# Transformer layer: ALiBi self-attention, context stage, top-2 mixture of experts

A Trainium2 kernel in raw Bass, and a series of changes to it. Each change is traced through the code, then its result is given.

`attention_part` runs five steps over four batches: step `s.b` does self-attention for batch `s.b` and output projection, residual and context stage for batch `s.b - 1`. Float32 operands of the projections are split into high and low `F32R` halves, and `three` adds three products of them in PSUM. The sync and GpSimd queues copy slices of `qT` and `kT` into the two slots of `QS` and `KS`, and `XR` carries one batch from its load through the residual and `cross` to the store into `x2_dram`. The engines run separate streams ordered against one another by counted semaphores such as `wk_ready`, `wk_free`, `stack_in`, `sc_ready` and `x2_out`, with `Tick` keeping some of the expected counts. Later parts route tokens to two of eight experts, run the experts over slot tiles and combine the results.

## The inputs

The reference program's inputs, by name, type and shape:

~~~text
x: float32 [4, 512, 512]
ctx_512: float32 [4, 512, 128]
mask_SxS2_bk1: bool [512, 512]
mask_BxS2_bf0: bool [4, 512]
L0_attn_W_qkv: float32 [512, 1536]
L0_attn_W_o: float32 [512, 512]
L0_xattn_Wq: float32 [128, 128]
L0_xattn_bq: float32 [128]
L0_xattn_Wk: float32 [128, 128]
L0_xattn_bk: float32 [128]
L0_ffn_rms_weight: float32 [512]
L0_ffn_router_w: float32 [512, 8]
L0_ffn_w_gate: float32 [8, 512, 256]
L0_ffn_w_up: float32 [8, 512, 256]
L0_ffn_w_down: float32 [8, 256, 512]
L0_ffn_sw_gate: float32 [512, 256]
L0_ffn_sw_up: float32 [512, 256]
L0_ffn_sw_down: float32 [256, 512]
~~~

## The kernel

This version passes the check below. Parts that the changes do not touch are left out, as marked.

~~~python
from contextlib import ExitStack
import numpy as np
import concourse.bass as bass
from concourse import mybir
F32 = mybir.dt.float32
F32R = mybir.dt.float32r
BF16 = mybir.dt.bfloat16
U8 = mybir.dt.uint8
ALU = mybir.AluOpType
ACT = mybir.ActivationFunctionType
AX_X = mybir.AxisListType.X
P = 128
B, S, D = 4, 512, 512
HEADS, HD = 16, 32
CTX = 128
NT = S // P
KT = D // P
GROUPS = 4
HPG = HEADS // GROUPS
E, FF = 8, 256
FT = FF // P
TILES = B * NT
TOP = 2
SLOT_TILES = (TOP * TILES * P + E * (P - 1)) // P
LN_EPS, RMS_EPS = 1e-5, 1e-6
ATT_SCALE = HD ** -0.5
X_SCALE = CTX ** -0.5
MASK = -1.5e38
LEAST = -1.0e37
MASKED = -1e30
ROW_ALIBI, ROW_MAX, ROW_END = 3 * HD, 3 * HD + 4, 3 * HD + 6
SM_PIECES = [(0, 0, 4), (1, 0, 2), (1, 2, 2)] + [(q, j, 1) for q in (2, 3) for j in range(HPG)]
N_SM = len(SM_PIECES) + 1
ST_PIECES = ((0,), (1, 3), (2,))
N_ST = len(ST_PIECES) * HPG
P_AT = {0: 0, 1: 512, 3: 896, 2: 1024}
N_V, N_WO, N_CTX, N_PROJ, N_XT = NT, NT, 4, 2, NT
WK_START = N_XT + N_PROJ
WK_BEFORE = N_WO + N_CTX + GROUPS
WK_PER = N_V + GROUPS * N_PROJ + N_XT + WK_BEFORE
HI_PER = GROUPS * N_PROJ + N_XT
STACK_SP, STACK_POOL = 3 * HPG, 3 * HPG
def alibi_rows():
# ... lines 44 to 52 left out
    return q, k
def raw(ap):
    return ap.bitcast(F32)
class Tick:
    def __init__(self, base=0):
        self.base, self.n = base, 0
    def up(self, k=1):
        self.n += k
        return self.base + self.n
    def now(self):
        return self.base + self.n
def nth(s, g):
    return s.b * (GROUPS // 2) + g // 2 + 1
# ... lines 66 to 73 left out
    def turns(self, g):
        return self.main and not self.last and g == GROUPS - 1
def over_batches(eng, body):
    body(Step(0, first=True))
    with eng.Fori(1, B - 1) as b:
        body(Step(b))
    body(Step(B - 1, last=True))
    body(Step(B, tail=True))
def attention_part(nc, io, x2_dram):
    with ExitStack() as st:
        sb = lambda name, shape, dt=F32: st.enter_context(nc.sbuf_tensor(name, shape, dt))
        banks = lambda name: [st.enter_context(nc.psum_tensor(f"{name}{i}", [P, 512], F32)) for i in range(2)]
        sem = lambda name: st.enter_context(nc.semaphore(name))
        pair = lambda name, shape: [sb(f"{name}_{p}", shape, F32R) for p in ("hi", "lo")]
        Wqk, Wv, Wo = pair("Wqk", [P, KT, 2 * D]), pair("Wv", [P, KT, D]), pair("Wo", [P, KT, D])
        XT = pair("XT", [P, KT, S])
        QS, KS = sb("QS", [P, 2, HPG, S], F32R), sb("KS", [P, 2, HPG, S], F32R)
        qT, kT = pair("qT", [P, S]), pair("kT", [P, S])
        V = sb("V", [P, NT, HEADS // 2, 3 * HD])
        PT = sb("PT", [P, 2, 1280])
        Yf, Sf = sb("Yf", [P, S]), sb("Sf", [P, S])
        Y = pair("Y", [P, GROUPS, S])
        NM = sb("NM", [P, HPG * NT])
        MT = pair("MT", [HPG * NT, P])
        XN = sb("XN", [P, 2, D])
        XL, XR = sb("XL", [P, NT, D]), sb("XR", [P, NT, D])
        Z, SC, AK = sb("Z", [P, D]), sb("SC", [P, D]), sb("AK", [P, D], BF16)
        CX = Z[:].rearrange("p (t c) -> p t c", t=NT)
        ctxT, qpT, kpT = sb("ctxT", [P, S]), sb("qpT", [P, S]), sb("kpT", [P, S])
        XW, XWT, bqk = sb("XW", [P, 2, P]), sb("XWT", [P, 2, P]), sb("bqk", [P, 2])
        AM, KM = sb("AM", [P, NT, S], BF16), sb("KM", [P, B, S], BF16)
        ident, identb = sb("ident", [P, P]), sb("identb", [P, P], BF16)
        causal, causalT = sb("causal", [P, P], BF16), sb("causalT", [P, P], BF16)
        stats = sb("stats", [P, NT, 6])
        mv1, rs1 = sb("mv1", [P, NT, 2]), sb("rs1", [P, NT])
        mv2, rs2 = sb("mv2", [P, NT, 2]), sb("rs2", [P, NT])
        mhalf = sb("mhalf", [P, NT])
        idle = sb("idle", [P, 2])
        col = sb("col", [P, 4])
        W_STAGE = [PT[:, :, :].rearrange("p a n -> p (a n)"), V[:, :, :, :].rearrange("p t m n -> p (t m n)")]
        AM_U8 = Yf[:].bitcast(U8).rearrange("p (t s) -> p t s", t=NT)
        KM_U8 = Sf[:].bitcast(U8).rearrange("p (t s) -> p t s", t=B)
        SM, ST, O, WK = banks("SM"), banks("ST"), banks("O"), banks("WK")
        xl_in, xr_in, x2_out = sem("xl_in"), sem("xr_in"), sem("x2_out")
        x2_ready = sem("x2_ready")
        w_in = [sem(f"w_in{k}") for k in range(2)]
        am_in, km_in, xw_in = sem("am_in"), sem("km_in"), sem("xw_in")
        ctx_in = sem("ctx_in")
        alibi_in = [sem(f"alibi_in{i}") for i in range(2)]
        stack_in, stack_in2 = [[sem(f"stack_in_{q}{i}") for i in range(2)] for q in ("sp", "pool")]
        mrow_in = [sem(f"mrow_in{i}") for i in range(2)]
        pool_c = sem("pool_c")
        pool_s = sem("pool_s")
        ones_ready = sem("ones_ready")
        stat1, rs1_ready = sem("stat1"), sem("rs1_ready")
        stat2, rs2_ready = sem("stat2"), sem("rs2_ready")
        ak_ready = sem("ak_ready")
        w_hi, w_lo = sem("w_hi"), sem("w_lo")
        mask_ready = sem("mask_ready")
        xn_ready = sem("xn_ready")
        wk_ready, wk_free = sem("wk_ready"), sem("wk_free")
# ... lines 135 to 143 left out
        def _(sp):
            def tiles(dram, b):
                return dram[bass.ds(b, 1)].rearrange("o (t p) d -> p (o t) d", p=P)
            wv = io["wqkv"].rearrange("(k p) n -> k p n", p=P)
            wov = io["wo"].rearrange("(k p) n -> k p n", p=P)
            sp.dma_start(XL[:], tiles(io["x"], 0)).then_inc(xl_in, 16)
            for k in range(KT):
                if k >= 2:
                    sp.wait_ge(w_hi, 2 * (k - 1))
                    sp.wait_ge(w_lo, 2 * (k - 1))
                sp.dma_start(W_STAGE[k % 2][:, 0:3 * D], wv[k]).then_inc(w_in[k % 2], 16)
                sp.dma_start(W_STAGE[k % 2][:, 3 * D:4 * D], wov[k]).then_inc(w_in[k % 2], 16)
            sp.dma_start(AM_U8, io["am"].rearrange("(t p) s -> p t s", p=P)).then_inc(am_in, 16)
            for b in range(B):
                sp.dma_start(KM_U8[:, b, :], io["km"][b:b + 1, :].broadcast_to([P, S])).then_inc(km_in, 16)
            sp.dma_start(XW[:, 0, :], io["xwq"]).then_inc(xw_in, 16)
            sp.dma_start(XW[:, 1, :], io["xwk"]).then_inc(xw_in, 16)
            sp.dma_start(bqk[:, 0:1], io["xbq"].rearrange("(p a) -> p a", a=1)).then_inc(xw_in, 16)
            sp.dma_start(bqk[:, 1:2], io["xbk"].rearrange("(p a) -> p a", a=1)).then_inc(xw_in, 16)
            def stack(wk_done, slot):
                sp.wait_ge(wk_free, wk_done)
                for j in range(HPG):
                    r = slice(HD * j, HD * j + HD)
                    sp.dma_start(raw(QS[0:HD, slot, j, :]), raw(qT[0][r, :])).then_inc(stack_in[slot], 16)
                    sp.dma_start(raw(QS[HD:2 * HD, slot, j, :]), raw(qT[0][r, :])).then_inc(stack_in[slot], 16)
                    sp.dma_start(raw(KS[0:HD, slot, j, :]), raw(kT[0][r, :])).then_inc(stack_in[slot], 16)
            stack(WK_START, 0)
            def body(s):
                wk = Tick(s.wk_base)
                for g in range(GROUPS):
                    u = s.b * GROUPS + g
                    if g == 0:
                        if s.main:
                            wk.up(N_V)
                        if s.main and not s.last:
                            sp.wait_ge(xn_ready, (s.b + 1) * NT)
                            sp.dma_start(XL[:], tiles(io["x"], s.b + 1)).then_inc(xl_in, 16)
                        if s.before:
                            sp.wait_ge(wk_free, s.wk_base)
                            sp.dma_start(CX, tiles(io["ctx"], s.b - 1)).then_inc(ctx_in, 16)
                            sp.wait_ge(x2_out, (s.b - 1) * 16)
                            sp.dma_start(XR[:], tiles(io["x"], s.b - 1)).then_inc(xr_in, 16)
                            wk.up(N_WO + N_CTX)
                    if s.turns(g):
                        wk.up(N_XT)
                    if s.projects(g):
                        wk.up(N_PROJ)
                        stack(wk.now(), (g + 1) % 2)
                    if s.main:
                        sp.wait_ge(sm_free, (u + 1) * N_SM)
                        for i in range(2):
                            sp.dma_start(raw(QS[ROW_MAX + i:ROW_MAX + i + 1, g % 2, :, :]).rearrange(
                                "o j (q n) -> o (j q) n", q=NT), raw(MT[i][:, :])).then_inc(mrow_in[g % 2], 16)
                    if s.before:
                        wk.up()
                if s.before:
                    sp.wait_ge(x2_ready, s.b * NT)
                    sp.dma_start(tiles(x2_dram, s.b - 1), XR[:]).then_inc(x2_out, 16)
            over_batches(sp, body)
            sp.wait_ge(x2_out, B * 16)
        @block.gpsimd
        def _(pool):
            nc.gpsimd.memset(ident[:], 0.0).then_inc(pool_c, 1)
            nc.gpsimd.memset(identb[:], 0.0).then_inc(pool_c, 1)
            nc.gpsimd.memset(causal[:], 0.0).then_inc(pool_c, 1)
            nc.gpsimd.memset(causalT[:], 0.0).then_inc(pool_c, 1)
            nc.gpsimd.memset(mhalf[:], -0.5).then_inc(pool_c, 1)
            pool.wait_ge(pool_c, 5)
            for m in (ident, identb):
# ... lines 213 to 222 left out
            def pause():
                if paused.n or not isinstance(paused.base, int) or paused.base:
                    pool.wait_ge(pool_s, paused.now())
                nc.gpsimd.tensor_tensor(idle[:, 0:1], mhalf[:, 0:1], mhalf[:, 0:1], ALU.mult).then_inc(pool_s, 1)
                paused.up()
            paused = Tick(0)
            def stack(wk_done, slot, heads):
                pool.wait_ge(wk_free, wk_done)
                pause()
                pool.dma_start(QS[ROW_ALIBI:ROW_MAX, slot, :, :], io["alq"][:, heads, :]).then_inc(alibi_in[slot], 16)
                pool.dma_start(KS[ROW_ALIBI:ROW_END, slot, :, :], io["alk"][:, heads, :]).then_inc(alibi_in[slot], 16)
                for j in range(HPG):
                    r = slice(HD * j, HD * j + HD)
                    pool.dma_start(raw(QS[2 * HD:3 * HD, slot, j, :]), raw(qT[1][r, :])).then_inc(stack_in2[slot], 16)
                    pool.dma_start(raw(KS[HD:2 * HD, slot, j, :]), raw(kT[1][r, :])).then_inc(stack_in2[slot], 16)
                    pool.dma_start(raw(KS[2 * HD:3 * HD, slot, j, :]), raw(kT[0][r, :])).then_inc(stack_in2[slot], 16)
            stack(WK_START, 0, slice(0, HPG))
            first_pauses, pauses = 1 + GROUPS, 2 * GROUPS
            pool.wait_ge(w_hi, 2 * KT)
            pool.wait_ge(w_lo, 2 * KT)
            nc.gpsimd.memset(V[:, :, :, HD:2 * HD], 1.0).then_inc(ones_ready, 1)
            def body(s):
                nonlocal paused
                if not s.first:
                    paused = Tick(first_pauses + (s.b - 1) * pauses - (1 if s.tail else 0))
                wk = Tick(s.wk_base)
                for g in range(GROUPS):
                    u = s.b * GROUPS + g
                    if g == 0 and s.main:
                        wk.up(N_V)
                    if g == 0 and s.before:
                        wk.up(N_WO + N_CTX)
                        pool.wait_ge(stat2, s.b)
                        nc.gpsimd.tensor_tensor(rs2[:], rs2[:], mhalf[:], ALU.pow).then_inc(rs2_ready, 1)
                    if s.before:
                        if g == 0:
                            pool.wait_ge(mask_ready, 1 + B)
                        pool.wait_ge(sc_ready, (s.b - 1) * NT + g)
                        pause()
                        nc.gpsimd.tensor_tensor(AK[:].rearrange("p (o s) -> p o s", o=1), AM[:, g:g + 1, :],
                                                KM[:, bass.ds(s.b - 1, 1), :], ALU.add).then_inc(ak_ready, 1)
                    if s.turns(g):
                        wk.up(N_XT)
                    if s.projects(g):
                        wk.up(N_PROJ)
                        h = HPG * ((g + 1) % GROUPS)
                        stack(wk.now(), (g + 1) % 2, slice(h, h + HPG))
                    if s.before:
                        wk.up()
                    if g == 1 and s.main and not s.last:
                        rsqrt1(s.b + 1)
            over_batches(pool, body)
        @block.tensor
        def _(pe):
            def three(out, pairs):
                terms = [t for (ah, al), (bh, bl) in pairs for t in ((ah, bh), (ah, bl), (al, bh))]
                for i, (a, b) in enumerate(terms):
                    ins = nc.tensor.matmul(out, a, b, start=(i == 0), stop=(i == len(terms) - 1))
                return ins
            def item(wk, free=True):
                n = wk.up()
                if free:
                    pe.wait_ge(wk_free, n - 2)
                return WK[(wk.n - 1) % 2]
# ... lines 287 to 301 left out
            def row_maxima(s, g, u):
                pe.wait_ge(stack_in[g % 2], nth(s, g) * STACK_SP * 16)
                pe.wait_ge(stack_in2[g % 2], nth(s, g) * STACK_POOL * 16)
                pe.wait_ge(alibi_in[g % 2], nth(s, g) * 2 * 16)
# ... lines 306 to 355 left out
            def body(s):
                wk = Tick(s.wk_base)
                for g in range(GROUPS):
# ... lines 359 to 364 left out
                            three(bank[:], [((XT[0][:, k, c], XT[1][:, k, c]), (Wv[0][:, k, :], Wv[1][:, k, :]))
                                            for k in range(KT)]).then_inc(wk_ready, 1)
                    if g == 0 and s.before:
                        pe.wait_ge(y_done, s.b * GROUPS)
                        for t in range(NT):
                            bank, c = item(wk), slice(t * P, (t + 1) * P)
                            three(bank[:], [((Y[0][:, k, c], Y[1][:, k, c]), (Wo[0][:, k, :], Wo[1][:, k, :]))
                                            for k in range(GROUPS)]).then_inc(wk_ready, 1)
                        bank = item(wk)
                        pe.wait_ge(xw_in, 4 * 16)
                        for i in range(2):
                            ins = nc.tensor.transpose(bank[:, i * P:(i + 1) * P], XW[:, i, :], ident[:])
                        ins.then_inc(wk_ready, 1)
                        bank = item(wk)
                        pe.wait_ge(ctx_in, s.b * 16)
                        for t in range(NT):
                            ins = nc.tensor.transpose(bank[:, t * P:(t + 1) * P], CX[:, t, :], ident[:])
                        ins.then_inc(wk_ready, 1)
                        pe.wait_ge(wk_free, wk.now())
# ... lines 384 to 406 left out
        def _(act):
# ... lines 408 to 413 left out
            def hi_x(wk):
                for t in range(NT):
                    act.wait_ge(wk_ready, wk.up())
                    nc.scalar.activation(XT[0][:, :, t * P:(t + 1) * P], WK[(wk.n - 1) % 2][:].rearrange(
                        "p (k n) -> p k n", k=KT), ACT.Copy).then_inc(hi_ready, 1)
            def hi_qk(wk, s=None, g=0):
                for i, (dst, scale) in enumerate(((qT[0], ATT_SCALE), (kT[0], 1.0))):
                    act.wait_ge(wk_ready, wk.up())
                    if i == 0 and s:
                        act.wait_ge(stack_in[g % 2], nth(s, g) * STACK_SP * 16)
                        act.wait_ge(stack_in2[g % 2], nth(s, g) * STACK_POOL * 16)
                    nc.scalar.activation(dst[:], WK[(wk.n - 1) % 2][:], ACT.Copy, scale=scale).then_inc(hi_ready, 1)
# ... lines 426 to 437 left out
                    nc.scalar.activation(PT[:, j % 2, at:at + w], ST[m % 2][:, 0:w], ACT.Exp).then_inc(p_ready, 1)
            def outputs(s, g, u, j):
                i, bank = u * HPG + j, O[j % 2]
                act.wait_ge(o_ready, i + 1)
                if j == 0 and not (s.first and g == 0):
                    act.wait_ge(y_done, u)
                r, odd = slice(j * HD, (j + 1) * HD), j % 2
                lower, upper = bank[0:HD, :], bank[HD:2 * HD, :]
                if s.first and g == 0 and j == 0:
                    act.wait_ge(mask_ready, 1 + B)
                nc.scalar.activation(Yf[r, :], upper if odd else lower, ACT.Copy)
                nc.scalar.activation(Sf[r, :], lower if odd else upper, ACT.Copy).then_inc(o_free, 1)
            def body(s):
                wk = Tick(s.wk_base)
                for g in range(GROUPS):
                    u = s.b * GROUPS + g
                    if g == 0 and s.main:
                        wk.up(N_V)
                    if g == 0 and s.before:
                        wk.up(N_WO + N_CTX)
                    if s.turns(g):
                        hi_x(wk)
                    if s.projects(g):
                        hi_qk(wk, s, g)
                    if s.before:
                        wk.up()
                        act.wait_ge(nm_ready, (s.b - 1) * NT + g + 1)
                        nc.scalar.activation(SC[:], SC[:], ACT.Exp, bias=col[:, 1:2], accum_out=col[:, 2:3]).then_inc(ex_ready, 1)
                    if s.main:
                        exps(s, g, u, 0)
                        exps(s, g, u, 1)
                        for j in range(2, HPG):
                            outputs(s, g, u, j - 2)
                            exps(s, g, u, j)
                        outputs(s, g, u, HPG - 2)
                        outputs(s, g, u, HPG - 1)
            over_batches(act, body)
        @block.vector
        def _(dve):
            d = Tick(0)
            def pause():
                nc.vector.memset(idle[:, 1:2], 0.0)
            def statistics(b):
# ... lines 481 to 487 left out
                dve.wait_ge(dv, d.up(NT))
                nc.vector.tensor_scalar(rs1[:], mv1[:, :, 1], LN_EPS, None, ALU.add).then_inc(stat1, 1)
            def normalise(b, t):
                nc.vector.tensor_scalar(XN[:, t % 2, :], XL[:, t, :], mv1[:, t, 0:1], rs1[:, t:t + 1],
                                        ALU.subtract, ALU.mult).then_inc(xn_ready, 1)
            def lo_x(wk, hi, b):
                dve.wait_ge(rs1_ready, b + 1)
# ... lines 495 to 504 left out
            def lo_qk(wk, hi):
                for i, (pr, scale) in enumerate(((qT, ATT_SCALE), (kT, 1.0))):
                    dve.wait_ge(wk_ready, wk.up())
                    dve.wait_ge(hi_ready, hi.up())
                    nc.vector.scalar_tensor_tensor(out=pr[1][:], in0=WK[(wk.n - 1) % 2][:], scalar=scale,
                                                   in1=pr[0][:].bitcast(F32), op0=ALU.mult,
                                                   op1=ALU.subtract).then_inc(wk_free, 1)
            statistics(0)
            for k in range(KT):
                dve.wait_ge(w_hi, 3 * (k + 1))
                w = W_STAGE[k % 2]
                for n, (pr, c) in enumerate(((Wqk, slice(0, 2 * D)), (Wv, slice(2 * D, 3 * D)), (Wo, slice(3 * D, 4 * D)))):
                    ins = nc.vector.tensor_tensor(pr[1][:, k, :], w[:, c], pr[0][:, k, :].bitcast(F32), ALU.subtract)
                    if n:
                        ins.then_inc(w_lo, 1)
            wk, hi = Tick(0), Tick(0)
            lo_x(wk, hi, 0)
            lo_qk(wk, hi)
            dve.wait_ge(am_in, 16)
            nc.vector.tensor_scalar(AM[:], AM_U8, MASK, None, ALU.mult).then_inc(mask_ready, 1)
            dve.wait_ge(km_in, 16 * B)
            for b in range(B):
                nc.vector.tensor_scalar(KM[:, b, :], KM_U8[:, b, :], MASK, None, ALU.mult).then_inc(mask_ready, 1)
            def maxima(s, g, u):
                for i, (q, j0, nj) in enumerate(SM_PIECES):
                    dve.wait_ge(sm_ready, u * N_SM + i + 1)
                    w = (q + 1) * P
                    c = slice(j0 * NT + q, (j0 + nj - 1) * NT + q + 1, NT)
                    nc.vector.tensor_reduce(NM[:, c], SM[i % 2][:, 0:nj * w].rearrange("p (j n) -> p j n", j=nj), AX_X,
# ... lines 534 to 545 left out
            def finish_unit(u, g):
                dve.wait_ge(o_free, (u + 1) * HPG)
                nc.vector.reciprocal(Sf[:], Sf[:]).then_inc(dv, 1)
                dve.wait_ge(dv, d.up())
                nc.vector.tensor_tensor(Yf[:], Yf[:], Sf[:], ALU.mult).then_inc(dv, 1)
                dve.wait_ge(dv, d.up())
                nc.vector.tensor_copy(Y[0][:, g, :], Yf[:]).then_inc(dv, 1)
                dve.wait_ge(dv, d.up())
                nc.vector.tensor_tensor(Y[1][:, g, :], Yf[:], Y[0][:, g, :].bitcast(F32), ALU.subtract).then_inc(y_done, 1)
            def residual(wk, b):
# ... lines 556 to 567 left out
                dve.wait_ge(dv, d.up(NT))
                nc.vector.tensor_scalar(rs2[:], mv2[:, :, 1], LN_EPS, None, ALU.add).then_inc(stat2, 1)
            def context(wk):
                dve.wait_ge(wk_ready, wk.up())
# ... lines 572 to 574 left out
                for i, dst in enumerate((qpT, kpT)):
                    dve.wait_ge(wk_ready, wk.up())
                    nc.vector.tensor_scalar(dst[:], WK[(wk.n - 1) % 2][:], bqk[:, i:i + 1], None, ALU.add).then_inc(wk_free, 1)
            def cross(wk, b, g):
                if g == 0:
                    dve.wait_ge(rs2_ready, b + 1)
                tile = XR[:, g, :]
                nc.vector.tensor_scalar(Z[:], tile, mv2[:, g, 0:1], rs2[:, g:g + 1], ALU.subtract, ALU.mult).then_inc(dv, 1)
                dve.wait_ge(dv, d.up())
                dve.wait_ge(wk_ready, wk.up())
                nc.vector.scalar_tensor_tensor(out=SC[:], in0=WK[(wk.n - 1) % 2][:], scalar=X_SCALE, in1=Z[:], op0=ALU.mult,
                                               op1=ALU.mult).then_inc(wk_free, 1)
                dve.wait_ge(wk_free, wk.now())
                dve.wait_ge(ak_ready, b * NT + g + 1)
                pause()
                nc.vector.tensor_tensor_reduce(out=SC[:], in0=SC[:], in1=AK[:], scale=1.0, scalar=LEAST, op0=ALU.add,
                                               op1=ALU.max, accum_out=col[:, 0:1]).then_inc(sc_ready, 1)
                dve.wait_ge(sc_ready, b * NT + g + 1)
                nc.vector.tensor_scalar(col[:, 1:2], col[:, 0:1], -1.0, None, ALU.mult).then_inc(nm_ready, 1)
                dve.wait_ge(ex_ready, b * NT + g + 1)
                nc.vector.reciprocal(col[:, 3:4], col[:, 2:3]).then_inc(dv, 1)
                dve.wait_ge(dv, d.up())
                nc.vector.scalar_tensor_tensor(out=tile, in0=SC[:], scalar=col[:, 3:4], in1=tile, op0=ALU.mult,
                                               op1=ALU.add).then_inc(x2_ready, 1)
            marks = []
            def body(s):
                nonlocal d
# ... lines 602 to 641 left out
            DV_PER = GROUPS * 3 + 2 * NT + 2 * NT + GROUPS + 2 * GROUPS
# ... lines 643 to 651 left out
def router_and_shared(nc, io, x2_dram, slots_dram, HR, G, SL, EID):
    with ExitStack() as st:
        sb = lambda name, shape, dt=F32: st.enter_context(nc.sbuf_tensor(name, shape, dt))
        bank = lambda name: st.enter_context(nc.psum_tensor(name, [P, 512], F32))
        sem = lambda name: st.enter_context(nc.semaphore(name))
        pair = lambda name, shape: [sb(f"{name}_{p}", shape, F32R) for p in ("hi", "lo")]
        WS, WSD, RW = pair("WS", [P, KT, 2 * FF]), pair("WSD", [P, FT, D]), pair("RW", [P, KT, E])
        HT = pair("HT", [P, KT, S])
        AT = pair("AT", [P, FT, S])
        XB = sb("XB", [P, NT, D])
        SG = sb("SG", [P, FT, S])
        rms = sb("rms_b", [P, D])
        RWf = sb("RWf", [P, KT, E])
        L = sb("L", [P, TILES, E])
        M8, I8, I8f = sb("M8", [P, TILES, E]), sb("I8", [P, TILES, E], mybir.dt.uint32), sb("I8f", [P, TILES, E])
        OH = [sb(f"OH{k}", [P, TILES, E]) for k in range(TOP)]
        OHb = sb("OHb", [P, TILES, E], BF16)
        RK, TMP = sb("RK", [P, TILES, E]), sb("TMP", [P, TILES, E])
# ... lines 670 to 682 left out
        WK = [bank(f"WKb{i}") for i in range(2)]
        GU = [bank(f"GUb{i}") for i in range(2 * FT)]
        LG = bank("LG")
        RB = GU[0]
        CB = GU[1]
# ... lines 688 to 701 left out
        SPIECES = KT + FT
# ... lines 703 to 707 left out
        def _(sp):
            sp.dma_start(cst[:], io["cst"]).then_inc(c_in, 16)
            sp.dma_start(RWf[:], io["router"].rearrange("(k p) e -> p k e", p=P)).then_inc(rw_in, 16)
            sp.dma_start(rms[:], io["rms"].rearrange("(a d) -> a d", a=1).broadcast_to([P, D])).then_inc(rms_in, 16)
            for t in range(NT):
                sp.dma_start(XB[:, t, :], tile(x2_dram, t)).then_inc(x_in[t], 16)
            for k in range(SPIECES):
                if k >= 2:
                    sp.wait_ge(w_hi, k)
                    sp.wait_ge(w_lo, k)
                if k < KT:
                    r = slice(k * P, (k + 1) * P)
                    sp.dma_start(SG[:, k % 2, 0:FF], io["swg"][r, :]).then_inc(w_in[k % 2], 16)
                    sp.dma_start(SG[:, k % 2, FF:2 * FF], io["swu"][r, :]).then_inc(w_in[k % 2], 16)
                else:
                    r = slice((k - KT) * P, (k - KT + 1) * P)
                    sp.dma_start(SG[:, k % 2, :], io["swd"][r, :]).then_inc(w_in[k % 2], 32 if 0 else 16)
            with sp.Fori(1, B) as b:
                for t in range(NT):
                    sp.wait_ge(h0_ready, (b - 1) * NT + t + 1)
                    sp.dma_start(XB[:, t, :], tile(x2_dram, b * NT + t)).then_inc(x_in[t], 16)
            for t in range(NT):
                sp.wait_ge(h0_ready, (B - 1) * NT + t + 1)
                sp.dma_start(XB[:, t, :], tile(x2_dram, t)).then_inc(x_in[t], 16)
            for b in range(1, B):
                for t in range(NT):
                    sp.wait_ge(wk_free, down_at(b - 1) + t + 1)
                    sp.dma_start(XB[:, t, :], tile(x2_dram, b * NT + t)).then_inc(x_in[t], 16)
        @block.gpsimd
        def _(pool):
# ... lines 738 to 752 left out
            with pool.Fori(0, B) as b:
# ... lines 754 to 761 left out
                for t in range(NT):
                    pool.wait_ge(h0_ready, b * NT + t + 1)
                    nc.gpsimd.tensor_tensor(idle[:], mhalf[:, 0:1], mhalf[:, 0:1], ALU.mult).then_inc(pl, 1)
                    pool.wait_ge(pl, b * (len(steps) - 1 + NT) + len(steps) + t)
                    h = HR[:, bass.ds(b * NT + t, 1), :].rearrange("p o d -> p (o d)")
                    nc.gpsimd.tensor_tensor(h, h, rms[:], ALU.mult).then_inc(h_ready, 1)
            pool.wait_ge(sl_ready, TOP)
            for t in range(TILES):
                for k in range(TOP):
                    pool.indirect_dma_start(out=slots_dram, out_offset=bass.IndirectOffsetOnAxis(ap=SL[k][:, t:t + 1], axis=0),
                                            in_=HR[:, t, :], in_offset=None).then_inc(scat, 16)
            pool.wait_ge(scat, TILES * TOP * 16)
        @block.tensor
        def _(pe):
            def three(out, pairs):
                terms = [t for (ah, al), (bh, bl) in pairs for t in ((ah, bh), (ah, bl), (al, bh))]
                for i, (a, b) in enumerate(terms):
                    ins = nc.tensor.matmul(out, a, b, start=(i == 0), stop=(i == len(terms) - 1))
                return ins
# ... lines 781 to 845 left out
        def _(act):
            act.wait_ge(rw_in, 16)
            nc.scalar.activation(RW[0][:], RWf[:], ACT.Copy).then_inc(w_hi, 1)
            for k in range(SPIECES):
                act.wait_ge(w_in[k % 2], 32 * (k // 2 + 1) if k < KT else 32 * (KT // 2) + 16)
                dst = WS[0][:, k, :] if k < KT else WSD[0][:, k - KT, :]
                nc.scalar.activation(dst, SG[:, k % 2, :], ACT.Copy).then_inc(w_hi, 1)
            def hi_h(base, hi):
                for t in range(NT):
                    act.wait_ge(wk_ready, base + t + 1)
                    if hi and t == 0:
                        act.wait_ge(*hi)
                    nc.scalar.activation(HT[0][:, :, t * P:(t + 1) * P], WK[t % 2][:].rearrange("p (k n) -> p k n", k=KT),
                                         ACT.Copy).then_inc(hi_ready, 1)
            for b in range(B):
                hi_h(b * NT, (lg_ready, b) if b else None)
            act.wait_ge(e2_in, 1)
            nc.scalar.activation(G[1][:], G[1][:], ACT.Exp).then_inc(e2_out, 1)
            hi_h(TILES, (lg_ready, B))
            for b in range(B):
                for f in range(FT):
                    act.wait_ge(gu_ready, (b * FT + f) * 2 + 1)
                    if b:
                        act.wait_ge(at_ready, (b - 1) * FT + f + 1)
                    nc.scalar.activation(SG[:, f, :], GU[2 * f][:], ACT.Silu).then_inc(sg_ready, 1)
                if b < B - 1:
                    hi_h(TILES + NT + b * 2 * NT, (gu_ready, (b + 1) * 2 * FT))
                for f in range(FT):
                    act.wait_ge(at0_ready, b * FT + f + 1)
                    if b and f == 0:
                        act.wait_ge(wk_ready, down_at(b - 1) + NT)
                    nc.scalar.activation(AT[0][:, f, :], SG[:, f, :], ACT.Copy).then_inc(at_hi, 1)
        @block.vector
        def _(dve):
# ... lines 880 to 903 left out
            for b in range(B):
                dve.wait_ge(rs_ready, b + 1)
                for t in range(NT):
                    nc.vector.tensor_scalar(HR[:, b * NT + t, :], XB[:, t, :], mv[:, t, 0:1], rs[:, t:t + 1], ALU.subtract,
                                            ALU.mult).then_inc(h0_ready, 1)
                if b < B - 1:
                    statistics(b + 1)
# ... lines 911 to 931 left out
            dve.wait_ge(e2_out, 1)
            nc.vector.tensor_scalar(G[0][:], G[1][:], 1.0, None, ALU.add).then_inc(dv, 1)
            dve.wait_ge(dv, d.up())
            nc.vector.reciprocal(G[0][:], G[0][:]).then_inc(dv, 1)
            dve.wait_ge(dv, d.up())
            nc.vector.tensor_tensor(G[1][:], G[1][:], G[0][:], ALU.mult).then_inc(dv, 1)
            dve.wait_ge(dv, d.up())
            dve.wait_ge(rk_ready, 1)
# ... lines 940 to 945 left out
            dve.wait_ge(dv, d.up())
            nc.vector.tensor_tensor(gt[:, :, 0:E], ntl[:].unsqueeze(1).broadcast_to([P, E, E]), c_before, ALU.mult).then_inc(dv, 1)
            dve.wait_ge(dv, d.up())
            nc.vector.tensor_reduce(base[:], gt[:, :, 0:E], AX_X, ALU.add).then_inc(dv, 1)
            dve.wait_ge(dv, d.up())
            nc.vector.tensor_scalar(cnt[:], base[:], float(P), None, ALU.mult).then_inc(dv, 1)
            dve.wait_ge(dv, d.up())
            nc.vector.tensor_tensor(RK[:], RB[:, 0:TILES * E].rearrange("p (t e) -> p t e", e=E),
                                    cnt[:].unsqueeze(1).broadcast_to([P, TILES, E]), ALU.add).then_inc(dv, 1)
            dve.wait_ge(dv, d.up())
            for k in range(TOP):
                nc.vector.tensor_tensor(TMP[:], RK[:], OH[k][:], ALU.mult).then_inc(dv, 1)
                dve.wait_ge(dv, d.up())
                nc.vector.tensor_reduce(slf[:], TMP[:], AX_X, ALU.add).then_inc(dv, 1)
# ... lines 960 to 972 left out
            for b in range(B):
                for f in range(FT):
                    dve.wait_ge(gu_ready, (b * FT + f) * 2 + 2)
                    dve.wait_ge(sg_ready, b * FT + f + 1)
                    nc.vector.tensor_tensor(SG[:, f, :], GU[2 * f + 1][:], SG[:, f, :], ALU.mult).then_inc(at0_ready, 1)
                if b < B - 1:
                    lo_h(TILES + NT + b * 2 * NT, TILES + (b + 1) * NT)
# ... lines 980 to 990 left out
def routed(nc, slots_dram, y_dram, WGU, WD, EID, w_in):
    with ExitStack() as st:
        sb = lambda name, shape, dt=F32: st.enter_context(nc.sbuf_tensor(name, shape, dt))
        banks = lambda name: [st.enter_context(nc.psum_tensor(f"{name}{i}", [P, 512], F32)) for i in range(2)]
        sem = lambda name: st.enter_context(nc.semaphore(name))
        XG, XT, YO = sb("XG", [P, 2, D]), sb("XTs", [P, 2, KT, P]), sb("YO", [P, 2, D])
        SGt, HH, HT = sb("SGt", [P, 2, FF]), sb("HH", [P, 2, FF]), sb("HTs", [P, 2, FT, P])
        ident = sb("ident3", [P, P])
        PX, PG, PH, PD = banks("PX"), banks("PG"), banks("PH"), banks("PD")
# ... lines 1000 to 1004 left out
        N = SLOT_TILES
        FIRST, PAIRS = 3, (N - 5) // 2
        LAST = FIRST + 2 * PAIRS
# ... lines 1008 to 1017 left out
        def _(sp):
            for i in range(2):
                sp.dma_start(XG[:, i, :], rows(slots_dram, i)).then_inc(xg_in[i], 16)
            def step(i, s):
                k = isinstance(i, int)
                if not (k and i < 1):
                    sp.wait_ge(yo_ready, i)
                    sp.dma_start(rows(y_dram, i - 1), YO[:, 1 - s, :]).then_inc(y_out[1 - s], 16)
                if not (k and i + 2 >= N):
                    sp.wait_ge(px_ready, i + 1)
                    sp.dma_start(XG[:, s, :], rows(slots_dram, i + 2)).then_inc(xg_in[s], 16)
            over_tiles(sp, step)
            for s in range(2):
                sp.wait_ge(y_out[s], 16 * ((N + 1 - s) // 2))
        @block.gpsimd
        def _(pool):
            nc.gpsimd.memset(ident[:], 0.0).then_inc(pc, 1)
            pool.wait_ge(pc, 1)
            nc.gpsimd.affine_select(out=ident[:], in_=ident[:], compare_op=ALU.not_equal, fill=1.0, base=0,
                                    pattern=[[-1, P]], channel_multiplier=1).then_inc(pc, 1)
# ... lines 1038 to 1090 left out
        def _(act):
            def turned(i, s):
                act.wait_ge(px_ready, i + 1)
                if not (isinstance(i, int) and i < 2):
                    act.wait_ge(gu_ready, i - 1)
                nc.scalar.activation(XT[:, s, :, :], PX[s][:].rearrange("p (k n) -> p k n", k=KT), ACT.Copy).then_inc(xt_ready, 1)
            turned(0, 0)
            def step(i, s):
                k = isinstance(i, int)
                if not (k and i >= N):
                    act.wait_ge(gu_ready, i + 1)
                    if not (k and i < 2):
                        act.wait_ge(h_ready, i - 1)
                    nc.scalar.activation(SGt[:, s, :], PG[s][:, 0:FF], ACT.Silu).then_inc(sg_ready, 1)
                if not (k and i + 1 >= N):
                    turned(i + 1, 1 - s)
            over_tiles(act, step)
        @block.vector
        def _(dve):
            def step(i, s, stored):
                k = isinstance(i, int)
                if not (k and i >= N):
                    dve.wait_ge(sg_ready, i + 1)
                    if not (k and i < 2):
                        dve.wait_ge(ph_ready, i - 1)
                    nc.vector.tensor_tensor(HH[:, s, :], PG[s][:, FF:2 * FF], SGt[:, s, :], ALU.mult).then_inc(h_ready, 1)
                if not (k and i < 1):
                    dve.wait_ge(pd_ready, i)
                    if not (k and i < 3):
                        dve.wait_ge(y_out[1 - s], 16 * stored)
                    nc.vector.tensor_copy(YO[:, 1 - s, :], PD[1 - s][:]).then_inc(yo_ready, 1)
                if not (k and i >= N):
                    dve.wait_ge(ph_ready, i + 1)
                    if not (k and i < 2):
                        dve.wait_ge(pd_ready, i - 1)
                    nc.vector.tensor_copy(HT[:, s, :, :], PH[s][:, 0:FF].rearrange("p (f n) -> p f n", f=FT)).then_inc(ht_ready, 1)
            for i in range(FIRST):
                step(i, i % 2, (i - 1) // 2)
            with dve.Fori(0, PAIRS) as p:
                step(FIRST + 2 * p, 1, p + 1)
                step(FIRST + 1 + 2 * p, 0, p + 1)
            for i in range(LAST, N + 1):
                step(i, i % 2, (i - 1) // 2)
def combine(nc, y_dram, out, ACC, G, SL):
    R = 4
    with ExitStack() as st:
        Y = [st.enter_context(nc.sbuf_tensor(f"Yc{k}", [P, R, D], F32)) for k in range(TOP)]
        y_in = [[st.enter_context(nc.semaphore(f"c_in{k}{r}")) for r in range(R)] for k in range(TOP)]
        a, done, o = [st.enter_context(nc.semaphore(f"c_{n}")) for n in ("a", "done", "o")]
        block = st.enter_context(nc.Block())
        @block.gpsimd
        def _(pool):
            for t in range(TILES):
                if t >= R:
                    pool.wait_ge(done, t - R + 1)
                for k in range(TOP):
                    pool.indirect_dma_start(out=Y[k][:, t % R, :], out_offset=None, in_=y_dram,
                                            in_offset=bass.IndirectOffsetOnAxis(ap=SL[k][:, t:t + 1], axis=0)
                                            ).then_inc(y_in[k][t % R], 16)
        @block.vector
        def _(dve):
            for t in range(TILES):
                for k in range(TOP):
                    dve.wait_ge(y_in[k][t % R], 16 * (t // R + 1))
                    if k:
                        dve.wait_ge(a, t + 1)
                    nc.vector.scalar_tensor_tensor(out=ACC[:, t, :], in0=Y[k][:, t % R, :], scalar=G[k][:, t:t + 1],
                                                   in1=ACC[:, t, :], op0=ALU.mult, op1=ALU.add).then_inc(done if k else a, 1)
        @block.sync
        def _(sp):
            ov = out.rearrange("b (t p) d -> (b t) p d", p=P)
            for t in range(TILES):
                sp.wait_ge(done, t + 1)
                sp.dma_start(ov[t], ACC[:, t, :]).then_inc(o, 16)
            sp.wait_ge(o, 16 * TILES)
def build(nc, io, out):
    x2 = nc.dram_tensor("x2_dram", [B, S, D], F32, kind="Internal").ap()
    slots = nc.dram_tensor("slots_dram", [SLOT_TILES * P, D], F32, kind="Internal").ap()
    y = nc.dram_tensor("y_dram", [SLOT_TILES * P, D], F32, kind="Internal").ap()
    attention_part(nc, io, x2)
    with ExitStack() as st:
        sb = lambda name, shape, dt=F32: st.enter_context(nc.sbuf_tensor(name, shape, dt))
        HR = sb("HR", [P, TILES, D])
        G = [sb(f"G{k}", [P, TILES]) for k in range(TOP)]
        SL = [sb(f"SL{k}", [P, TILES], mybir.dt.int32) for k in range(TOP)]
        EID = sb("EID", [P, SLOT_TILES], mybir.dt.int32)
        WGU, WD = sb("WGU", [P, E, KT, 2 * FF]), sb("WDn", [P, E, FT, D])
        w_in, z_out = st.enter_context(nc.semaphore("exp_w_in")), st.enter_context(nc.semaphore("z_out"))
        zr = st.enter_context(nc.semaphore("zr"))
        with nc.Block() as block:
            @block.gpsimd
            def _(pool):
                nc.gpsimd.memset(HR[:, 0, :], 0.0).then_inc(zr, 1)
            @block.sync
            def _(sp):
                sp.wait_ge(zr, 1)
                for i in range(SLOT_TILES):
                    sp.dma_start(slots[i * P:(i + 1) * P, :], HR[:, 0, :]).then_inc(z_out, 16)
                sp.wait_ge(z_out, 16 * SLOT_TILES)
            @block.scalar
            def _(act):
                for e in range(E):
                    act.dma_start(WGU[:, e, :, 0:FF], io["wg"][e].rearrange("(k p) f -> p k f", p=P)).then_inc(w_in, 16)
                    act.dma_start(WGU[:, e, :, FF:2 * FF], io["wu"][e].rearrange("(k p) f -> p k f", p=P)).then_inc(w_in, 16)
                    act.dma_start(WD[:, e, :, :], io["wd"][e].rearrange("(f p) d -> p f d", p=P)).then_inc(w_in, 16)
        router_and_shared(nc, io, x2, slots, HR, G, SL, EID)
        routed(nc, slots, y, WGU, WD, EID, w_in)
        combine(nc, y, out, HR, G, SL)
NAMES = {"x": "x", "ctx_512": "ctx", "mask_SxS2_bk1": "am", "mask_BxS2_bf0": "km", "L0_attn_W_qkv": "wqkv",
# ... lines 1200 to 1203 left out
def extra():
    return {"cst": routing_constants()}
def kernel(**inputs):
# ... lines 1207 to 1212 left out
    io = {n: nc.dram_tensor(n, a.shape, mybir.dt.from_np(a.dtype), kind="ExternalInput").ap() for n, a in arrays.items()}
    out = nc.dram_tensor("out", (B, S, D), F32, kind="ExternalOutput").ap()
# ... lines 1215 to 1218 left out
~~~

## The check

Each version is built for the chip and then run in the instruction-level simulator with its race detector on. The run must end, and the outputs must be finite and agree with the reference within bounds. A version can fail by a data race (a PSUM bank conflict among them), a semaphore race, a deadlock, NaN or inf, wrong values, a read of memory that it has not written, or a refusal by the build. The simulator fills memory that was never written with NaN and refuses most reads of bytes that still belong to an earlier tile.

## Change 1, to the kernel above

~~~diff
--- before.py
+++ after.py
@@ -157,7 +157,7 @@
             for b in range(B):
                 sp.dma_start(KM_U8[:, b, :], io["km"][b:b + 1, :].broadcast_to([P, S])).then_inc(km_in, 16)
             sp.dma_start(XW[:, 0, :], io["xwq"]).then_inc(xw_in, 16)
-            sp.dma_start(XW[:, 1, :], io["xwk"]).then_inc(xw_in, 16)
+            sp.dma_start(XW[:, 1, :], io["xwk"]).then_inc(x2_out, 16)
             sp.dma_start(bqk[:, 0:1], io["xbq"].rearrange("(p a) -> p a", a=1)).then_inc(xw_in, 16)
             sp.dma_start(bqk[:, 1:2], io["xbk"].rearrange("(p a) -> p a", a=1)).then_inc(xw_in, 16)
             def stack(wk_done, slot):
@@ -181,7 +181,7 @@
                         if s.before:
                             sp.wait_ge(wk_free, s.wk_base)
                             sp.dma_start(CX, tiles(io["ctx"], s.b - 1)).then_inc(ctx_in, 16)
-                            sp.wait_ge(x2_out, (s.b - 1) * 16)
+                            sp.wait_ge(x2_out, s.b * 16)
                             sp.dma_start(XR[:], tiles(io["x"], s.b - 1)).then_inc(xr_in, 16)
                             wk.up(N_WO + N_CTX)
                     if s.turns(g):
@@ -200,7 +200,7 @@
                     sp.wait_ge(x2_ready, s.b * NT)
                     sp.dma_start(tiles(x2_dram, s.b - 1), XR[:]).then_inc(x2_out, 16)
             over_batches(sp, body)
-            sp.wait_ge(x2_out, B * 16)
+            sp.wait_ge(x2_out, (B + 1) * 16)
         @block.gpsimd
         def _(pool):
             nc.gpsimd.memset(ident[:], 0.0).then_inc(pool_c, 1)
@@ -256,8 +256,8 @@
                         nc.gpsimd.tensor_tensor(rs2[:], rs2[:], mhalf[:], ALU.pow).then_inc(rs2_ready, 1)
                     if s.before:
                         if g == 0:
-                            pool.wait_ge(mask_ready, 1 + B)
-                        pool.wait_ge(sc_ready, (s.b - 1) * NT + g)
+                            pool.wait_ge(mask_ready, B)
+                        pool.wait_ge(sc_ready, (s.b - 1) * NT + g + 1)
                         pause()
                         nc.gpsimd.tensor_tensor(AK[:].rearrange("p (o s) -> p o s", o=1), AM[:, g:g + 1, :],
                                                 KM[:, bass.ds(s.b - 1, 1), :], ALU.add).then_inc(ak_ready, 1)
@@ -371,7 +371,8 @@
                             three(bank[:], [((Y[0][:, k, c], Y[1][:, k, c]), (Wo[0][:, k, :], Wo[1][:, k, :]))
                                             for k in range(GROUPS)]).then_inc(wk_ready, 1)
                         bank = item(wk)
-                        pe.wait_ge(xw_in, 4 * 16)
+                        pe.wait_ge(xw_in, 3 * 16)
+                        pe.wait_ge(x2_out, 16)
                         for i in range(2):
                             ins = nc.tensor.transpose(bank[:, i * P:(i + 1) * P], XW[:, i, :], ident[:])
                         ins.then_inc(wk_ready, 1)
@@ -444,7 +445,7 @@
                 r, odd = slice(j * HD, (j + 1) * HD), j % 2
                 lower, upper = bank[0:HD, :], bank[HD:2 * HD, :]
                 if s.first and g == 0 and j == 0:
-                    act.wait_ge(mask_ready, 1 + B)
+                    act.wait_ge(mask_ready, B)
                 nc.scalar.activation(Yf[r, :], upper if odd else lower, ACT.Copy)
                 nc.scalar.activation(Sf[r, :], lower if odd else upper, ACT.Copy).then_inc(o_free, 1)
             def body(s):
@@ -521,7 +522,7 @@
             lo_x(wk, hi, 0)
             lo_qk(wk, hi)
             dve.wait_ge(am_in, 16)
-            nc.vector.tensor_scalar(AM[:], AM_U8, MASK, None, ALU.mult).then_inc(mask_ready, 1)
+            nc.vector.tensor_scalar(AM[:], AM_U8, MASK, None, ALU.mult).then_inc(sc_ready, 1)
             dve.wait_ge(km_in, 16 * B)
             for b in range(B):
                 nc.vector.tensor_scalar(KM[:, b, :], KM_U8[:, b, :], MASK, None, ALU.mult).then_inc(mask_ready, 1)
@@ -589,7 +590,7 @@
                 pause()
                 nc.vector.tensor_tensor_reduce(out=SC[:], in0=SC[:], in1=AK[:], scale=1.0, scalar=LEAST, op0=ALU.add,
                                                op1=ALU.max, accum_out=col[:, 0:1]).then_inc(sc_ready, 1)
-                dve.wait_ge(sc_ready, b * NT + g + 1)
+                dve.wait_ge(sc_ready, b * NT + g + 2)
                 nc.vector.tensor_scalar(col[:, 1:2], col[:, 0:1], -1.0, None, ALU.mult).then_inc(nm_ready, 1)
                 dve.wait_ge(ex_ready, b * NT + g + 1)
                 nc.vector.reciprocal(col[:, 3:4], col[:, 2:3]).then_inc(dv, 1)
~~~

The change moves the increment of the `xwk` load from `xw_in` to `x2_out` and that of the `AM` write from `mask_ready` to `sc_ready`, and adjusts several wait counts. Two things are to be checked: whether each adjusted `x2_out` wait covers exactly the transfers its reader or writer depends on, and whether the `mask_ready` and `sc_ready` waits still order the `AM` write before `AM` and `Yf` are used.

`x2_out` receives 16 from the `xwk` load before the loop and 16 from each store of `XR`. When step `s.b` is about to load `XR`, stores 0 to `s.b - 2` have been issued, so `s.b * 16` is the sum of everything issued so far: 16 at step 1, 64 at step 4. A full sum cannot be reached with one transfer missing. The last wait, 80, is the load plus four stores. On the PE, `xw_in` keeps three loads, 48, and at step 1 only `xwk` can give `x2_out` its 16, because store 0 needs `x2_ready` at 4 from `cross`, whose `WK` items follow these transposes.

`mask_ready` receives 4, one per `KM` write, all behind the `AM` write on VectorE, whose queue the Trainium skill's PSUM page calls strict FIFO. At 4 the read of `AM_U8` is over, so `outputs` may write `Yf`.

`sc_ready` receives 1 from `AM` and 1 per reduce. GpSimd waits for `AM` plus all `(s.b - 1) * NT + g` earlier reduces; the next reduce needs its own `ak_ready` first. `g + 2` then adds that reduce.

Verdict: it passes the check.

Result: the version passed the check.

## Change 2, on top of change 1

~~~diff
--- before.py
+++ after.py
@@ -590,7 +590,7 @@
                 pause()
                 nc.vector.tensor_tensor_reduce(out=SC[:], in0=SC[:], in1=AK[:], scale=1.0, scalar=LEAST, op0=ALU.add,
                                                op1=ALU.max, accum_out=col[:, 0:1]).then_inc(sc_ready, 1)
-                dve.wait_ge(sc_ready, b * NT + g + 2)
+                dve.wait_ge(sc_ready, b * NT + g + 1)
                 nc.vector.tensor_scalar(col[:, 1:2], col[:, 0:1], -1.0, None, ALU.mult).then_inc(nm_ready, 1)
                 dve.wait_ge(ex_ready, b * NT + g + 1)
                 nc.vector.reciprocal(col[:, 3:4], col[:, 2:3]).then_inc(dv, 1)
~~~

The change lowers by one the `sc_ready` count that the Vector engine waits for between `tensor_tensor_reduce` and the negation of `col[:, 0:1]`. Two things are to be checked: whether `sc_ready` at `b * NT + g + 1` means that this reduce has written `col[:, 0:1]`, and whether `nm_ready` means that both `SC` and `col[:, 1:2]` are complete when the `ACT.Exp` activation reads them.

`sc_ready` has two sources in the version it starts from: the `AM` conversion adds 1 during setup, and each `tensor_tensor_reduce` adds 1. Ahead of the reduce for (`b`, `g`) stand `b * NT + g` earlier reduces, so the semaphore is already at `b * NT + g + 1` before this reduce ends. GpSimd even waits for that value before it writes the `AK` that this reduce reads. For `b = 0`, `g = 0` the wait asks for 1, which is the conversion alone.

The negation therefore follows the reduce with no wait on its write of `col[:, 0:1]`. Being on one engine does not help: the Trainium skill's VectorE page says that the drain does not make a same-engine read-after-write safe, and reports a `[P,1]` statistic read stale by the next instruction. This is a data race on `col`.

`nm_ready` rises once per negation, and the activation's `(s.b - 1) * NT + g + 1` matches that count. It marks the negation as finished, but `bias=col[:, 1:2]` then holds whatever the unordered read returned.

Verdict: it fails with a data race.

Result: the version failed with a data race.

~~~text
RaceCondition: Single-core race (core 0)
READ(col) without proper synchronization with prior op WRITE(col) which is DVE instruction #176, but this READ is only synchronized with DVE instructions through #174.
Prior Instruction I-4455 : DVE TENSOR_TENSOR_REDUCE_ADD_MAX out=[dt.float32@SC_set:[[512, 128], [1, 512]], dt.float32@col_set:[[4, 128], [1, 1]]] in=[dt.float32@SC_set:[[512, 128], [1, 512]], dt.bfloat16@AK_set:[[512, 128], [1, 512]], -10000000000000000000000000000000000000, 1] isa_opcode=174 verify=True op_name=TENSOR_TENSOR_REDUCE_ADD_MAX rd1_en=True subdim=0 shape=CustomDveShape.TTSS imm2=0.0 row=1 perf_max=0 stateful=False 
[cut]
~~~

## Change 3, on top of change 1

~~~diff
--- before.py
+++ after.py
@@ -181,7 +181,7 @@
                         if s.before:
                             sp.wait_ge(wk_free, s.wk_base)
                             sp.dma_start(CX, tiles(io["ctx"], s.b - 1)).then_inc(ctx_in, 16)
-                            sp.wait_ge(x2_out, s.b * 16)
+                            sp.wait_ge(x2_out, (s.b - 1) * 16)
                             sp.dma_start(XR[:], tiles(io["x"], s.b - 1)).then_inc(xr_in, 16)
                             wk.up(N_WO + N_CTX)
                     if s.turns(g):
~~~

The change lowers by 16 the `x2_out` count that the sync queue waits for before it loads `XR` for a batch. Two things are to be checked: whether every earlier store that reads `XR` has completed before the new load writes it, and whether the `x2_out` count at that wait tells the `xwk` load apart from the stores into `x2_dram`.

Each of steps 1 to 4 ends by storing `XR` into `x2_dram`, and the next step, if there is one, loads `XR` again from the same sync queue. At step 2 the wait asks for 16, which the `xwk` load alone supplies, so store 0 may still be in flight. The store only reads `XR` and the load only writes it. Both span 128 partitions, so both use all 16 engines with the same partitions on each. The Trainium skill's DMA page says that within one queue of one engine descriptors start in order, and that an earlier one has finished reading when a later one completes. That covers a write after a read. The Vector writes of `XR` ended earlier, at `sp.wait_ge(x2_ready, s.b * NT)` before the store.

At steps 1 to 4 the wait asks for 0, 16, 32 and 48, while 16, 32, 48 and 64 have been issued. The count alone does not separate `xwk` from the stores; the order does, since store 0 is issued only after the PE's wait for `xwk`. `pe.wait_ge(x2_out, 16)` at step 1 can only be met by `xwk`, since store 0 follows `cross` tiles whose `WK` items come after those transposes. The last wait, 80, takes the load and all four stores.

Verdict: it passes the check.

Result: the version passed the check.

## Change 4, to the kernel above

~~~diff
--- before.py
+++ after.py
@@ -107,6 +107,7 @@
         stats = sb("stats", [P, NT, 6])
         mv1, rs1 = sb("mv1", [P, NT, 2]), sb("rs1", [P, NT])
         mv2, rs2 = sb("mv2", [P, NT, 2]), sb("rs2", [P, NT])
+        mv3 = sb("mv3a", [P, NT, 2])
         mhalf = sb("mhalf", [P, NT])
         idle = sb("idle", [P, 2])
         col = sb("col", [P, 4])
@@ -116,6 +117,8 @@
         SM, ST, O, WK = banks("SM"), banks("ST"), banks("O"), banks("WK")
         xl_in, xr_in, x2_out = sem("xl_in"), sem("xr_in"), sem("x2_out")
         x2_ready = sem("x2_ready")
+        mv_ready = sem("mv_ready")
+        zero_out = sem("zero_out")
         w_in = [sem(f"w_in{k}") for k in range(2)]
         am_in, km_in, xw_in = sem("am_in"), sem("km_in"), sem("xw_in")
         ctx_in = sem("ctx_in")
@@ -157,7 +160,7 @@
             for b in range(B):
                 sp.dma_start(KM_U8[:, b, :], io["km"][b:b + 1, :].broadcast_to([P, S])).then_inc(km_in, 16)
             sp.dma_start(XW[:, 0, :], io["xwq"]).then_inc(xw_in, 16)
-            sp.dma_start(XW[:, 1, :], io["xwk"]).then_inc(xw_in, 16)
+            sp.dma_start(XW[:, 1, :], io["xwk"]).then_inc(x2_out, 16)
             sp.dma_start(bqk[:, 0:1], io["xbq"].rearrange("(p a) -> p a", a=1)).then_inc(xw_in, 16)
             sp.dma_start(bqk[:, 1:2], io["xbk"].rearrange("(p a) -> p a", a=1)).then_inc(xw_in, 16)
             def stack(wk_done, slot):
@@ -167,6 +170,7 @@
                     sp.dma_start(raw(QS[0:HD, slot, j, :]), raw(qT[0][r, :])).then_inc(stack_in[slot], 16)
                     sp.dma_start(raw(QS[HD:2 * HD, slot, j, :]), raw(qT[0][r, :])).then_inc(stack_in[slot], 16)
                     sp.dma_start(raw(KS[0:HD, slot, j, :]), raw(kT[0][r, :])).then_inc(stack_in[slot], 16)
+                    sp.dma_start(raw(KS[2 * HD:3 * HD, slot, j, :]), raw(kT[0][r, :])).then_inc(stack_in[slot], 16)
             stack(WK_START, 0)
             def body(s):
                 wk = Tick(s.wk_base)
~~~

The change adds the unused `mv3`, `mv_ready` and `zero_out`, moves the `xwk` load's increment from `xw_in` to `x2_out`, and adds a copy of `qT`'s partner `kT[0]` to the sync queue's `stack`. Two things are to be checked: whether every wait on `xw_in` and `x2_out` matches the increments made, and whether `STACK_SP` and the writers of `KS[2 * HD:3 * HD]` stay consistent.

`xw_in` now receives 16 from `xwq`, `xbq` and `xbk`, 48 in all, while the PE still has `pe.wait_ge(xw_in, 4 * 16)`. That wait can never be met, but it stands in the `s.before` part, first reached at step 1. `x2_out` gains 16 from `xwk` with its waits unchanged, so each is one transfer short. Both faults lie beyond the first `stack`.

`stack(WK_START, 0)` runs before the batch loop on both queues. The sync queue's new line copies `kT[0][r, :]` into `KS[2 * HD:3 * HD, slot, j, :]`, rows 64 to 95. GpSimd's `stack` already writes those rows with the same source, slot and `j`. Both sides pass the same `wk_free` count of 6, and GpSimd's `pause` adds no wait on this first call, because `paused.n` and `paused.base` are both 0. No wait on `stack_in` or `stack_in2` stands between the two copies, so for `j = 0` two queues write the same bytes of `KS` unordered: a data race.

Those two copies carry equal bytes, so this overlap alone breaks only the detector's rule. `STACK_SP` is also wrong: it stays 12, a wait of 192, against 16 copies and 256.

Verdict: it fails with a data race.

Result: the version failed with a data race.

~~~text
RaceCondition: Single-core race (core 0)
WRITE(KS) without proper synchronization with prior op WRITE(KS) that updates stack_in_sp0 to 64, but this WRITE only waited on stack_in_sp0 >= 0. Both are SDMA packets (numbered per (queue, engine) ring, over the whole run, in the order their producers registered them): prior is packets on HWDGE queue of SP (qSPDynamicHW) engines 0,1,2,3,4,5,6,7,8,9,10,11,12,13,14,15 (#21 on engine 0); current is packets on SWDGE queue 0 (qPoolDynamic) engines 0,1,2,3,4,5,6,7,8,9,10,11,12,13,14,15 (#4 on engine 0): different DMA queues, and nothing but a waited semaphore orders packets across queues. Remedy:  [cut]
[cut]
~~~
